# A change to a kernel

A Trainium2 kernel in raw Bass. Each change is traced through the code before it is run; then its result is given, and at the end why.

## The inputs

From the reference program:

~~~python
kernel_name = 'mk_flamingo_gated_d4_seqx_r8_63cf46'
~~~

The reference program's inputs, by name, type and shape:

~~~text
x: float32 [4, 256, 128]
ctx_1024: float32 [4, 1601, 128]
ctxb_2048x8: float32 [4, 1601, 8]
mask_1x1xSxS2_bk1: bool [1, 1, 256, 1601]
g_xattn: float32 [4]
g_ffn: float32 [4]
L0_xattn_Wq: float32 [128, 128]
L0_xattn_bq: float32 [128]
L0_xattn_Wk: float32 [128, 128]
L0_xattn_bk: float32 [128]
L0_xattn_Wv: float32 [128, 128]
L0_xattn_bv: float32 [128]
L0_xattn_Wo: float32 [128, 128]
L0_xattn_bo: float32 [128]
L0_ffn_W_fc: float32 [512, 128]
L0_ffn_ln_w: float32 [512]
L0_ffn_ln_b: float32 [512]
L0_ffn_W_proj: float32 [128, 512]
L1_xattn_q_w: float32 [128, 128]
L1_xattn_q_b: float32 [128]
L1_xattn_k_w: float32 [128, 128]
L1_xattn_k_b: float32 [128]
L1_xattn_v_w: float32 [128, 128]
L1_xattn_v_b: float32 [128]
L1_xattn_kg_w: float32 [128, 128]
L1_xattn_kg_b: float32 [128]
L1_xattn_vg_w: float32 [128, 128]
L1_xattn_vg_b: float32 [128]
L1_xattn_out_w: float32 [128, 128]
L1_xattn_out_b: float32 [128]
L1_xattn_gate: float32 []
L1_ffn_Wr: float32 [128, 8]
L1_ffn_W1: float32 [8, 128, 512]
L1_ffn_b1: float32 [8, 512]
L1_ffn_W2: float32 [8, 512, 128]
L1_ffn_b2: float32 [8, 128]
L2_xattn_wq: float32 [128, 128]
L2_xattn_wk: float32 [128, 128]
L2_xattn_wv: float32 [128, 128]
L2_xattn_wo: float32 [128, 128]
L2_ffn_w_freq_real: float32 [128, 128]
L2_ffn_w_freq_imag: float32 [128, 128]
L2_ffn_bias: float32 [128]
L3_xattn_Wq: float32 [128, 128]
L3_xattn_Wk: float32 [128, 128]
L3_xattn_Wv: float32 [128, 128]
L3_xattn_Wo: float32 [128, 128]
L3_ffn_gate_w: float32 [128, 8]
L3_ffn_gate_b: float32 [8]
L3_ffn_w1: float32 [8, 128, 256]
L3_ffn_b1: float32 [8, 256]
L3_ffn_w2: float32 [8, 256, 128]
L3_ffn_b2: float32 [8, 128]
~~~

## The kernel

This version passes the check below. Parts that the changes do not touch are left out, as marked.

~~~python
from contextlib import ExitStack
import concourse.bass as bass
from concourse import mybir
F32 = mybir.dt.float32
F16 = mybir.dt.float16
U8 = mybir.dt.uint8
ALU = mybir.AluOpType
ACT = mybir.ActivationFunctionType
AX = mybir.AxisListType
P = 128
B, S, D = 4, 256, 128
H, DH = 16, 8
S2 = 1601
TOK = B * S
NT = TOK // P
QT = S // P
HG = 4
UNITS = B * H // HG
PAUSE = 2
PAIRS = HG // 2
R = 32
KQ = 3 * DH
KM = KQ + 2
SCALE = 1.0 / DH ** 0.5
# ... lines 25 to 31 left out
LKT = S // P
VW = D
E1, HID0, HID1, HID3 = 8, 512, 512, 256
def chunk_cols(nk):
    if nk == S2:
        w = S2 // 4
        return [(0, w + 1, 2), (2 * w + 1, w, 2)]
    return [(0, nk, 1)]
# ... lines 40 to 44 left out
class Run:
    def __init__(self, index, layer, nk, mask, before):
        self.index, self.layer, self.nk, self.mask = index, layer, nk, mask
        self.ctx = {0: 0, 2: 1, 3: 2, 4: 3}.get(index)
        self.local = nk == S
        self.turn, self.ahead = (2, 9) if self.local else (3, 7)
        self.pause = 0 if self.local else PAUSE
        self.tail = 3 if self.local else 20
        self.chunks = chunk_cols(nk)
        self.kt = (nk + P - 1) // P
        self.fills = PAIRS * self.kt
        self.c = QT * HG * len(self.chunks)
        self.uses = self.c + 1
        self.banks = ring(2 * self.fills, 3)
        self.u0 = before.u0 + UNITS if before else 0
        self.use0 = before.use0 + UNITS * before.uses if before else 0
        self.fill0 = before.fill0 + UNITS * before.fills if before else 0
        self.step0 = before.step0 + UNITS * before.kt if before else 0
    def keys(self, s):
        return min(P, self.nk - s * P)
    def back(self, f):
        return next(d for d in range(1, 9) if self.banks[f - d] == self.banks[f])
    def use(self, n, k, first=False):
        return self.use0 + (k - (k > self.turn) if first else n * self.uses - 1 + k)
    def slot(self, par, k, first=False):
        return (k - (k > self.turn) if first else par + 1 + k) % 2
    def pieces(self, first=False):
        return [(k, None if k == self.turn else k - (k > self.turn)) for k in range(self.uses) if not (first and k == self.turn)]
def runs():
    out = []
    for layer, nk, mask in ((0, S2, False), (1, S, False), (1, S2, False), (2, S2, False), (3, S2, True)):
        out.append(Run(len(out), layer, nk, mask, out[-1] if out else None))
    return out
RUNS = runs()
LOCAL = 1
IN_DMAS = 16 * (1 + HG) // 2
FREE_SCORE, FREE_EXP, FREE_PT, FREE_PV = 2, 5, 2, 1
# ... lines 82 to 113 left out
def flamingo(nc, a, out, last=4.0):
    ctx = ExitStack()
    with ctx:
        def sb(name, shape, dt=F32):
            return ctx.enter_context(nc.sbuf_tensor(name, shape, dt))
        def sem(name):
            return ctx.enter_context(nc.semaphore(name))
# ... lines 121 to 137 left out
        v_all = sb("v_all", [P, B, KT, VW])
        v_loc = sb("v_loc", [P, B, LKT, VW])
        gate = sb("gate", [P, B, KT])
        gate_e = sb("gate_e", [P, B, KT])
        qf = sb("qf", [P, TOK])
        q1c = sb("q1c", [P, TOK], F16)
        q2c = sb("q2c", [P, TOK], F16)
        kp1 = [sb(f"kp1_{i}", [P, S2 + 1], F16) for i in range(2)]
        kp2 = [sb(f"kp2_{i}", [P, S2 + 1], F16) for i in range(2)]
        qp1 = [sb(f"qp1_{i}", [P, HG, S], F16) for i in range(2)]
        qp2 = [sb(f"qp2_{i}", [P, HG, S], F16) for i in range(2)]
        vg = [sb(f"vg_{i}", [P, KT, HG, R]) for i in range(2)]
        early_mem = [sb(f"early_{i}", [P, 2, HG, S]) for i in range(2)]
        pt = [m[:, 0, :, :] for m in early_mem]
        mx = [sb(f"mx_{i}", [P, QT * HG, 2]) for i in range(2)]
        nm = [sb(f"nm_{i}", [P, QT, HG]) for i in range(2)]
        nmc = [sb(f"nmc_{i}", [P, QT, HG]) for i in range(2)]
        m16 = [sb(f"m16_{i}", [P, QT, 2, HG], F16) for i in range(2)]
        ms = [sb(f"ms_{i}", [2 * HG, S], F16) for i in range(2)]
        mask01 = sb("mask01", [P, QT, S2], F16)
        mask_add = sb("mask_add", [P, QT, 4, S2 // 4 + 1], F16)
        o_all = sb("o_all", [P, UNITS, S])
        on = sb("on", [P, NT, D])
# ... lines 161 to 207 left out
        mask8 = kp1[1][:, 0:S2].bitcast(U8).rearrange("p (t n) -> p t n", t=QT)
        wfc_raw = kp1[0][:, 0:2 * HID0].bitcast(F32).rearrange("p (c d) -> p c d", d=D)
        wpr_raw = kp2[0][:, 0:2 * HID0].bitcast(F32)
        gate_in = kp2[1][:, 0:2 * B * KT * 8].bitcast(F32).rearrange("p (b k c) -> p b k c", b=B, k=KT)
# ... lines 212 to 217 left out
        pa = [ctx.enter_context(nc.psum_tensor(f"score_ring_{i}", [P, 2, 512], F32)) for i in range(2)]
        pe_ = [ctx.enter_context(nc.psum_tensor(f"exp_ring_{i}", [P, 512], F32)) for i in range(3)]
        po = ctx.enter_context(nc.psum_tensor("pv_bank", [P, 512], F32))
        PB = [pa[0][:, 0, :], pa[0][:, 1, :], pa[1][:, 0, :], pa[1][:, 1, :],
              pe_[0][:, :], pe_[1][:, :], pe_[2][:, :], po[:, :]]
        ctxT_d = dram("ctxT_d", [B, P, S2], F32)
        k_d = [dram(f"k_d{r.index}", [UNITS, P, r.nk], F16) for r in RUNS]
        q_d = [dram(f"q_d{l}", [UNITS, P, S], F16) for l in range(4)]
        ld_x, ld_w, ld_wt, ld_cols, ld_rows, ld_mask, ld_gate, ld_misc, ld_fc = [
            sem(n) for n in ("ld_x", "ld_w", "ld_wt", "ld_cols", "ld_rows", "ld_mask", "ld_gate", "ld_misc", "ld_fc")]
        consts = sem("consts")
        dconst = sem("dconst")
        padded0, padded = sem("padded0"), sem("padded")
        w_turned, w_kept = sem("w_turned"), sem("w_kept")
        prep_v = sem("prep_v")
        prep_a = sem("prep_a")
        prep_p = sem("prep_p")
        ctx_t, ctx_e = sem("ctx_t"), sem("ctx_e")
        prep_w, prep_p0, f_ve, f_rs, r_acc = [sem(n) for n in ("prep_w", "prep_p0", "f_ve", "f_rs", "r_acc")]
        ctx_in, ctx_out, c_ld, k_out, in1, in2, m_in, e_w = [
            [sem(f"{n}_{i}") for i in range(2)] for n in ("ctx_in", "ctx_out", "c_ld", "k_out", "in1", "in2", "m_in", "e_w")]
        ln_st, ln_mv, ln_ve, ln_rs, ln_xn, ln_t, ln_xt = [
            sem(n) for n in ("ln_st", "ln_mv", "ln_ve", "ln_rs", "ln_xn", "ln_t", "ln_xt")]
        q_ps, q_f, q_1, q_2, q_out = [sem(n) for n in ("q_ps", "q_f", "q_1", "q_2", "q_out")]
        k_ps, v_ps, k_1, k_2, v_ok = [sem(n) for n in ("k_ps", "v_ps", "k_1", "k_2", "v_ok")]
        lk_ps, lk_1, lk_2, lk_out, lv_ok = [sem(n) for n in ("lk_ps", "lk_1", "lk_2", "lk_out", "lv_ok")]
        score, score_free = sem("score"), sem("score_free")
        q_kept = sem("q_kept")
        mx_done, m_ok = sem("mx_done"), sem("m_ok")
        fill, exped = sem("fill"), sem("exped")
        pv, o_ok, vg_ok = sem("pv"), sem("o_ok"), sem("vg_ok")
        o_t, o_rec, o_inv, o_n, o_add, on_t, on_e, y_ps, y_t, x_ok = [
            sem(n) for n in ("o_t", "o_rec", "o_inv", "o_n", "o_add", "on_t", "on_e", "y_ps", "y_t", "x_ok")]
        f_up, f_act, f_st0, f_st, f_n, f_t, f_ht, f_dn, f_x = [
            sem(n) for n in ("f_up", "f_act", "f_st0", "f_st", "f_n", "f_t", "f_ht", "f_dn", "f_x")]
        r_ps, r_v, r_a, r_ct, r_cc, r_b = [sem(n) for n in ("r_ps", "r_v", "r_a", "r_ct", "r_cc", "r_b")]
        e_up, e_act, e_dn, e_acc, e_b = [sem(n) for n in ("e_up", "e_act", "e_dn", "e_acc", "e_b")]
        stored, passed, passed_sp = sem("stored"), sem("passed"), sem("passed_sp")
        block = ctx.enter_context(nc.Block())
        sq = lambda name: wsq[:, SQ[name], :]
        col = lambda name, k=0: cols[:, (COL[name] if name else ZCOL) + k:(COL[name] if name else ZCOL) + k + 1]
        row = lambda name, n: spread[:, ROW[name or "zero"]:ROW[name or "zero"] + n]
        over = lambda ap, n: ap.unsqueeze(1).broadcast_to([P, n, ap.shape[-1]])
        parts = [l for l in range(4) if l < last]
        ffns = [l for l in range(4) if l + 0.5 < last]
        done = [r for r in RUNS if r.layer in parts]
        LN_T, LN_X = NT, 2
        def ln_at(layer, ffn):
            return 2 * layer + ffn
        def bases(n):
            return 16 * n
        units = range(UNITS)
        @block.sync
        def _(sp):
# ... lines 272 to 281 left out
            sp.wait_ge(dconst, 3)
            for name, k in COLS:
                src = a[name]
                if len(src.shape) == 2:
                    src = src.rearrange("e (c p) -> (e c) p", p=P)
                else:
                    src = src.rearrange("(c p) -> c p", p=P)
                sp.dma_start(cols_raw[COL[name]:COL[name] + k, :], src).then_inc(ld_cols, 16)
            for name, k in ROWS:
                if name != "zero":
                    src = a[name]
                    src = src.rearrange("(a n) -> a n", a=1) if len(src.shape) == 1 else src
                    sp.dma_start(rows[0:1, ROW[name]:ROW[name] + k], src).then_inc(ld_rows, 16)
            ctx_load(1)
            for b in range(B):
# ... lines 297 to 308 left out
            def split_rows(dst, b, part):
                v = dst[4 * b:4 * b + 4].rearrange("g (i r) n -> (g i) r n", r=R)
                return v[:, DH * part:DH * part + DH, :]
            def constant_rows(r):
                for b in range(B):
                    sp.dma_start(k_d[r.index][4 * b:4 * b + 4].rearrange("g (i r) n -> (g i) r n", r=R)[:, KQ:R, :],
                                 one16[:, 0:r.nk]).then_inc(padded0, 16)
            def k_prep(r):
                g = r.ctx
                if r.layer == 0:
                    sp.wait_ge(dconst, 4)
                    constant_rows(r)
                    ctx_load(2)
                else:
                    for i in range(2):
                        sp.wait_ge(ctx_out[i], 16 * B // 2)
                    c_load(r, g, 0)
                    c_load(r, g, 1)
                q_store(r.layer)
                for b in range(B):
                    if r.layer == 0:
                        sp.wait_ge(ctx_e, 4 * b + 4)
# ... lines 331 to 339 stand in the diff
                sp.wait_ge(v_ps, 4 * (n - 1))
                sp.dma_start(ctxT[:, b % 2, :], ctxT_d[b]).then_inc(c_ld[b % 2], 16)
            def k_store(r, g, b):
                n = B * g + b
                sp.wait_ge(k_1, 4 * (n + 1))
                for part in (0, 2):
                    sp.dma_start(split_rows(k_d[r.index], b, part), k1c[:, b % 2, 0:S2]).then_inc(k_out[b % 2], 16)
                sp.wait_ge(k_2, 4 * (n + 1))
                sp.dma_start(split_rows(k_d[r.index], b, 1), k2c[:, b % 2, 0:S2]).then_inc(k_out[b % 2], 16)
# ... lines 349 to 381 stand in the diff
                    unit(2 * t + 2, 0)
                unit(UNITS - 3, 1)
                unit(UNITS - 2, 0, p1=False)
                unit(UNITS - 1, 1, p1=False, p2=False)
            def experts(l, which, w_up_d, w_dn_d, hid):
                cc = hid // P
                with sp.Fori(0, E1 // 2) as t:
                    for k in range(2):
                        sp.wait_ge(e_dn, FREE_HID + 2 * E1 * which + 2 * (2 * t + k) - 2)
                        sp.dma_start(w_up[k][:, 0:hid], w_up_d[2 * t + k]).then_inc(e_w[k], 16)
                        sp.dma_start(w_dn[k][:, 0:cc, :],
                                     w_dn_d[2 * t + k].rearrange("(c p) d -> p c d", p=P)).then_inc(e_w[k], 16)
            for l in parts:
# ... lines 395 to 412 stand in the diff
                if l in ffns and l == 3:
                    experts(l, 1, a["L3_ffn_w1"], a["L3_ffn_w2"], HID3)
            sp.wait_ge(x_ok, NT * len(parts) + NT * len(ffns))
            sp.dma_start(out.rearrange("b (t p) d -> p (b t) d", p=P), x[:, :, :]).then_inc(stored, 16)
            sp.wait_ge(stored, 16)
        @block.gpsimd
        def _(pool):
            pool.memset(ident[:, :], 0.0).then_inc(consts, 1)
            pool.memset(ident16[:, :], 0.0).then_inc(consts, 1)
            pool.memset(mask_eye[:, :], 0.0).then_inc(consts, 1)
            pool.memset(earlier[:, :, :], 1.0).then_inc(consts, 1)
            pool.wait_ge(consts, 4)
            for m, v in ((ident, 1.0), (ident16, 1.0), (mask_eye, -BIG)):
                pool.affine_select(out=m[:, :], in_=m[:, :], compare_op=ALU.not_equal, fill=v, base=0,
                                   pattern=[[-1, P]], channel_multiplier=1).then_inc(consts, 1)
            pool.affine_select(out=earlier[:, :, :], in_=earlier[:, :, :], compare_op=ALU.is_gt, fill=0.0, base=0,
                               pattern=[[1, E1], [-1, E1]], channel_multiplier=0).then_inc(consts, 1)
# ... lines 430 to 433 left out
            def weights(which):
                for i, (name, turned) in which:
                    dst = wraw[:, TURNED.index(i), :] if turned else wsq[:, i, :]
# ... lines 437 to 445 left out
            def local_store():
                pool.wait_ge(lk_2, 2)
                for b in range(B):
                    rows_ = k_d[LOCAL][4 * b:4 * b + 4].rearrange("g (i r) n -> (g i) r n", r=R)
                    for part, src in ((0, lk1), (2, lk1), (1, lk2)):
                        pool.dma_start(rows_[:, DH * part:DH * part + DH, :], src[:, b * S:b * S + S]
                                       ).then_inc(lk_out, 16)
# ... lines 453 to 459 left out
            def unit_v(r):
# ... lines 461 to 463 left out
                else:
                    pool.wait_ge(v_ok, 4 * B * (r.ctx + 1))
                def copy(b, g, par):
                    src = v[:, b, :, R * g:R * g + R].rearrange("p k (j d) -> p k j d", d=DH)
                    if r.layer == 0:
                        pool.tensor_tensor(vg[par][:, :, :, 0:DH], src,
                                           gate[:, b, :].unsqueeze(2).unsqueeze(3).broadcast_to([P, KT, HG, DH]),
                                           ALU.mult).then_inc(vg_ok, 1)
                    else:
                        pool.tensor_copy(vg[par][:, 0:r.kt, :, 0:DH], src).then_inc(vg_ok, 1)
                for g in range(2):
                    if r.u0:
                        pool.wait_ge(pv, FREE_PT + r.step0)
                    copy(0, g, g)
                for g in range(2, 4):
                    pool.wait_ge(pv, FREE_PT + r.step0 + (g - 1) * r.kt)
                    copy(0, g, g % 2)
                with pool.Fori(1, B) as b:
                    for g in range(4):
                        pool.wait_ge(pv, FREE_PT + r.step0 + (4 * b + g - 1) * r.kt)
# ... lines 484 to 489 stand in the diff
                    weights([w for w in enumerate(SQUARE) if w[1][1]])
                    pool.wait_ge(dconst, 4)
                    for r in RUNS[1:]:
                        for b in range(B):
                            pool.dma_start(
                                k_d[r.index][4 * b:4 * b + 4].rearrange("g (i r) n -> (g i) r n", r=R)[:, KQ:R, :],
                                one16[:, 0:r.nk]).then_inc(padded, 16)
                    pool.wait_ge(prep_v, 3)
                for r in done:
                    if r.layer == l:
                        unit_v(r)
                if l == 1:
                    pool.wait_ge(o_n, NT * 3)
                    pool.tensor_tensor(on[:, :, :], on[:, :, :], on_loc[:, :, :], ALU.add).then_inc(o_add, 1)
                if l in ffns:
                    norm(ln_at(l, 1))
                    if l in (1, 3):
# ... lines 507 to 517 left out
        def _(act):
            act.sem_inc(exped, FREE_EXP)
            act.sem_inc(o_ok, FREE_PV)
# ... lines 521 to 535 left out
            def weights():
# ... lines 537 to 541 left out
                act.wait_ge(prep_v, 1)
# ... lines 543 to 564 left out
            def k_split(r):
                g = r.ctx
                w = S2 // 4
                for b in range(B):
                    n = B * g + b
                    if r.layer == 0:
                        if b == 2:
                            weights()
                        if b:
                            ctx_turned(b)
                    if n >= 2:
                        act.wait_ge(k_out[b % 2], 48 * (n // 2))
                    for c in range(4):
                        lo = c * w + min(c, 1)
                        act.wait_ge(k_ps, 4 * n + c + 1)
                        act.activation(k1c[:, b % 2, lo:lo + w + (c == 0)], PB[c][:, 0:w + (c == 0)], ACT.Identity,
                                       bias=col(BK[r.index])).then_inc(k_1, 1)
            def q_split(l):
                for m in range(2):
                    act.wait_ge(q_f, 2 * l + m + 1)
                    if l:
                        act.wait_ge(q_out, 16 * 12 * l)
                    act.activation(q1c[:, m * 512:m * 512 + 512], qf[:, m * 512:m * 512 + 512], ACT.Copy
                                   ).then_inc(q_1, 1)
            def local_split():
                for m in range(2):
                    act.wait_ge(lk_ps, m + 1)
                    act.activation(lk1[:, m * 512:m * 512 + 512], PB[2 + m], ACT.Identity,
                                   bias=col(BK[LOCAL])).then_inc(lk_1, 1)
            def attention(r):
                def evac(n):
                    act.wait_ge(pv, FREE_PT + r.step0 + (n + 1) * r.kt)
                    act.activation(o_all[:, n, :], po[:, 0:S], ACT.Copy).then_inc(o_ok, 1)
                def unit(n, par, prev=True):
                    for s in range(r.kt):
                        g = (par * r.kt + s) % 2
                        rows_ = r.keys(s)
                        act.wait_ge(pv, FREE_PT - 1 + r.step0 + n * r.kt + s)
                        for h in range(PAIRS):
                            act.wait_ge(fill, r.fill0 + n * r.fills + PAIRS * s + h + 1)
                            bank = pe_[r.banks[par * r.fills + PAIRS * s + h]]
                            act.activation(pt[g][0:rows_, 2 * h:2 * h + 2, :],
                                           bank[0:rows_, :].rearrange("p (i q) -> p i q", q=S),
# ... lines 608 to 611 left out
                with act.Fori(0, UNITS // 2 - 1) as t:
                    unit(2 * t + 1, 1)
                    unit(2 * t + 2, 0)
                unit(UNITS - 1, 1)
                evac(UNITS - 1)
# ... lines 617 to 648 left out
            for l in parts:
# ... lines 650 to 653 left out
                for r in done:
                    if r.layer == l and not r.local:
                        k_split(r)
                for r in done:
                    if r.layer == l:
# ... lines 659 to 671 left out
        def _(dve):
            dve.memset(cols_raw[:, :], 0.0).then_inc(dconst, 1)
            dve.memset(rows[0:1, :], 0.0).then_inc(dconst, 1)
            dve.memset(gate_in[:, :, :, :], 0.0).then_inc(dconst, 1)
            dve.memset(one16[:, :], 1.0).then_inc(dconst, 1)
            dve.memset(v_all[:, :, FULL, :], 0.0).then_inc(dconst, 1)
            for m in qp1:
                dve.memset(m[:, :, :], 0.0).then_inc(dconst, 1)
            def weights():
                dve.wait_ge(dconst, 5)
                dve.wait_ge(ld_fc, 32)
                dve.tensor_reduce(wabs[:, 0:1], wfc_raw[:, :, :].rearrange("p c d -> p (c d)"), AX.X, ALU.add,
                                  apply_absolute_value=True).then_inc(prep_w, 1)
                dve.tensor_reduce(wabs[:, 1:2], wpr_raw[:, :], AX.X, ALU.add, apply_absolute_value=True).then_inc(prep_w, 1)
                dve.wait_ge(prep_p0, 1)
                half = 0.5 / (HID0 * D)
                dve.tensor_scalar(whalf[:, 0, :], PB[7][:, 0:2], half, 0.5e-6, ALU.mult, ALU.add).then_inc(prep_w, 1)
                dve.wait_ge(prep_w, 3)
                dve.tensor_scalar(whalf[:, 1, :], whalf[:, 0, :], -1.0, None, ALU.mult).then_inc(prep_w, 1)
                dve.wait_ge(prep_w, 4)
                for k, src in enumerate((wfc_raw[:, :, :].rearrange("p c d -> p (c d)"), wpr_raw[:, :])):
                    dve.tensor_scalar(tern[:, k, :], src, whalf[:, 0, k:k + 1], None, ALU.is_gt).then_inc(prep_w, 1)
                    dve.tensor_scalar(tern_neg[:, k, :], src, whalf[:, 1, k:k + 1], None, ALU.is_lt).then_inc(prep_w, 1)
                dve.wait_ge(prep_w, 8)
                for k in range(2):
                    dve.tensor_tensor(tern[:, k, :], tern[:, k, :], tern_neg[:, k, :], ALU.subtract).then_inc(prep_w, 1)
                dve.wait_ge(ld_gate, 32 * B)
                dve.tensor_reduce(gate[:, :, :], gate_in[:, :, :, :], AX.X, ALU.add, apply_absolute_value=True
                                  ).then_inc(prep_v, 1)
                dve.wait_ge(prep_a, 6)
                dve.tensor_scalar(gate_e[:, :, :], gate_e[:, :, :], 1.0, None, ALU.add).then_inc(prep_v, 1)
                dve.wait_ge(prep_v, 2)
                dve.reciprocal(gate[:, :, :], gate_e[:, :, :]).then_inc(prep_v, 1)
                dve.tensor_scalar(lgate[:, 1:2], lgate[:, 0:1], 1.0, None, ALU.add).then_inc(prep_v, 1)
                dve.wait_ge(prep_v, 4)
                dve.reciprocal(lgate[:, 0:1], lgate[:, 1:2]).then_inc(prep_v, 1)
                dve.wait_ge(prep_v, 5)
                dve.tensor_scalar(lgate[:, 2:3], lgate[:, 0:1], -1.0, 1.0, ALU.mult, ALU.add).then_inc(prep_v, 1)
                dve.wait_ge(ld_mask, 16)
                dve.tensor_copy(mask01[:, :, :], mask8[:, :, :]).then_inc(prep_v, 1)
                for c, (lo, w, nb) in enumerate(chunk_cols(S2)):
                    for z in range(nb):
                        at = lo + z * (S2 // 4)
                        dve.tensor_scalar(mask_add[:, :, 2 * c + z, 0:w], mask8[:, :, at:at + w], -BIG, None, ALU.mult
                                          ).then_inc(prep_v, 1)
                dve.wait_ge(prep_v, 11)
            dve.sem_inc(score_free, FREE_SCORE)
# ... lines 719 to 734 left out
            def k_split(r):
                g = r.ctx
                w = S2 // 4
                for b in range(B):
                    n = B * g + b
                    if r.layer == 0 and b == 2:
                        weights()
                    if n >= 2:
                        dve.wait_ge(k_out[b % 2], 48 * (n // 2))
                    for c in range(4):
# ... lines 745 to 747 left out
                        dve.scalar_tensor_tensor(out=k2c[:, b % 2, lo:hi], in0=PB[c][:, 0:hi - lo],
                                                 scalar=col(BK[r.index]), in1=k1c[:, b % 2, lo:hi],
                                                 op0=ALU.add, op1=ALU.subtract).then_inc(k_2, 1)
                    for c in range(4):
# ... lines 752 to 754 left out
                        dve.tensor_tensor(v_all[0:pr, b, 4 * c:4 * c + k, :],
                                          PB[4 + c][0:pr, 0:k * VW].rearrange("p (k d) -> p k d", k=k),
                                          row(BV[r.index], D)[0:pr].unsqueeze(1).broadcast_to([pr, k, D]),
                                          ALU.add).then_inc(v_ok, 1)
            def q_split(l):
                if l:
                    dve.wait_ge(q_2, 2 * l)
                for m in range(2):
                    sl = slice(m * 512, m * 512 + 512)
                    dve.wait_ge(q_ps, 2 * l + m + 1)
                    dve.tensor_scalar(qf[:, sl], PB[2 + m], col(BQ[l]), SCALE, ALU.add, ALU.mult).then_inc(q_f, 1)
                for m in range(2):
                    sl = slice(m * 512, m * 512 + 512)
                    dve.wait_ge(q_1, 2 * l + m + 1)
                    dve.tensor_tensor(q2c[:, sl], qf[:, sl], q1c[:, sl], ALU.subtract).then_inc(q_2, 1)
            def local_split():
                dve.wait_ge(padded, 16 * B * (len(RUNS) - 1))
                for m in range(2):
                    sl = slice(m * 512, m * 512 + 512)
                    dve.wait_ge(lk_1, m + 1)
                    dve.scalar_tensor_tensor(out=lk2[:, sl], in0=PB[2 + m], scalar=col(BK[LOCAL]),
                                             in1=lk1[:, sl], op0=ALU.add, op1=ALU.subtract).then_inc(lk_2, 1)
                for m in range(2):
                    dve.wait_ge(lk_ps, 3 + m)
                    dve.tensor_tensor(v_loc[:, 2 * m:2 * m + 2, :, :],
                                      PB[4 + m].rearrange("p (b k d) -> p b k d", b=2, k=2),
                                      row(BV[LOCAL], D).unsqueeze(1).unsqueeze(1).broadcast_to([P, 2, 2, D]),
                                      ALU.add).then_inc(lv_ok, 4)
            def attention(r):
                cpt = len(r.chunks)
                def piece(n, par, k, j, first):
                    qt, c, i = j // (cpt * HG), j // HG % cpt, j % HG
                    lo, w, nb = r.chunks[c]
                    src = pa[r.slot(par, k, first)][:, 0:nb, 0:w]
                    dst = mx[par][:, qt * HG + i, c:c + 1]
                    dve.wait_ge(score, r.use(n, k, first) + 1)
                    if r.mask:
                        dve.wait_ge(score_free, r.use(n, k, first) + (k != r.turn + 1))
                        dve.sem_inc(passed, 1)
                        dve.tensor_tensor_reduce(
                            out=masked[j % 2][:, :, 0:w], in0=src,
                            in1=mask_add[:, qt, 2 * c:2 * c + 2, 0:w],
                            scale=1.0, scalar=-3.0e38, op0=ALU.add, op1=ALU.max,
                            accum_out=dst).then_inc(score_free, 1)
                    else:
                        dve.tensor_reduce(dst, src, AX.XY, ALU.max).then_inc(score_free, 1)
                def split_maxima(n, par, first):
                    dve.wait_ge(score_free, FREE_SCORE + r.use(n, r.uses - 1, first) + 1)
                    dve.tensor_reduce(nm[par][:, :, :].rearrange("p q i -> p (q i)"), mx[par][:, :, 0:cpt], AX.X,
                                      ALU.max, negate=True).then_inc(mx_done, 1)
                    dve.wait_ge(mx_done, 2 * (r.u0 + n) + 1)
                    dve.tensor_scalar(nmc[par][:, :, :], nm[par][:, :, :], -MIN_MAX if r.mask else 3.0e38, None,
                                      ALU.min).then_inc(mx_done, 1)
                    dve.wait_ge(mx_done, 2 * (r.u0 + n) + 2)
                    dve.tensor_copy(m16[par][:, :, 0, :], nmc[par][:, :, :]).then_inc(m_ok, 1)
                    dve.wait_ge(m_ok, 2 * (r.u0 + n) + 1)
                    dve.tensor_tensor(m16[par][:, :, 1, :], nmc[par][:, :, :], m16[par][:, :, 0, :],
                                      ALU.subtract).then_inc(m_ok, 1)
                def keep_rows(par, slot, use):
                    dve.wait_ge(score, use + 1)
                    dve.tensor_copy(ms[par][:, :], pa[slot][:, 0, :].bitcast(F16)[0:2 * HG, 0:S]
                                    ).then_inc(score_free, 1)
                def unit(n, par, first=False):
                    for k, j in r.pieces(first):
                        if j is None:
# ... lines 820 to 823 left out
                    if r.local:
                        dve.wait_ge(fill, r.fill0 + (n - 1) * r.fills)
                    dve.tensor_copy(qp2[par][:, :, :], qp1[par][:, :, :]).then_inc(q_kept, 1)
                unit(0, 0, first=True)
                with dve.Fori(0, UNITS // 2 - 1) as t:
                    unit(2 * t + 1, 1)
                    unit(2 * t + 2, 0)
                unit(UNITS - 1, 1)
                keep_rows(1, 1, r.use0 + UNITS * r.uses - 1)
            def heads_out(r):
                dst = on_loc if r.local else on
                bank = lambda T: PB[T % 4].rearrange("p (h c) -> p h c", c=R)
                for m in range(0, NT, 4):
                    for T in range(m, m + 4):
                        dve.wait_ge(o_t, NT * r.index + T + 1)
                        dve.tensor_scalar(rec0[:, T, :], bank(T)[:, :, DH], TINY, None, ALU.max).then_inc(o_rec, 1)
                    dve.wait_ge(o_rec, NT * r.index + m + 4)
                    dve.reciprocal(rec[:, m:m + 4, :], rec0[:, m:m + 4, :]).then_inc(o_inv, 1)
                    dve.wait_ge(o_inv, 2 * r.index + m // 4 + 1)
                    coef = 1.0 if r.layer != 1 else lgate[:, 0:1] if r.local else lgate[:, 2:3]
                    for T in range(m, m + 4):
                        dve.scalar_tensor_tensor(
                            out=dst[:, T, :].rearrange("p (h d) -> p h d", d=DH), in0=bank(T)[:, :, 0:DH], scalar=coef,
                            in1=rec[:, T, :].unsqueeze(2).broadcast_to([P, H, DH]), op0=ALU.mult, op1=ALU.mult
                            ).then_inc(o_n, 1)
            def residual(s, bank_of, bias, gate_col, ready, at, then):
                for m in range(2):
# ... lines 851 to 857 left out
                    if then is not None:
# ... lines 859 to 940 left out
            def experts_out(which, s, gate_col, then):
                dve.wait_ge(e_acc, 8 + 4 * 2 * E1 * (which + 1))
                for m in range(2):
# ... lines 944 to 946 left out
                    if then is not None:
# ... lines 948 to 951 left out
            for l in parts:
# ... lines 953 to 956 left out
                for r in done:
                    if r.layer == l and not r.local:
                        k_split(r)
                for r in done:
                    if r.layer == l:
                        attention(r)
                        heads_out(r)
# ... lines 964 to 980 left out
        def _(pe):
# ... lines 982 to 1005 left out
            def weights():
# ... lines 1007 to 1013 left out
                pe.wait_ge(prep_w, 2)
                pe.matmul(PB[7][:, 0:2], ones[:, :], wabs[:, :], start=True, stop=True).then_inc(prep_p0, 1)
                pe.wait_ge(prep_w, 10)
# ... lines 1017 to 1038 left out
            def kv(r):
                g = r.ctx
                w = S2 // 4
                pe.wait_ge(q_f, 2 * (r.layer + 1))
                for b in range(B):
                    n = B * g + b
                    if r.layer == 0:
# ... lines 1046 to 1050 left out
                    else:
                        pe.wait_ge(c_ld[b % 2], 16 * ((n - B) // 2 + 1))
                    for c in range(4):
# ... lines 1054 to 1056 left out
                        pe.matmul(PB[c][:, 0:w + (c == 0)], sq(WK[r.index]), ctxT[:, b % 2, lo:lo + w + (c == 0)],
                                  start=True, stop=True).then_inc(k_ps, 1)
                    for c in range(4):
                        if b:
                            pe.wait_ge(v_ok, 4 * (n - 1) + c + 1)
                        for k in range(4 * c, min(4 * c + 4, KT)):
                            pr = P if k < FULL else TAIL
                            ins = pe.matmul(PB[4 + c][0:pr, (k % 4) * VW:(k % 4) * VW + VW],
                                            ctxT[:, b % 2, k * P:k * P + pr], sq(WV[r.index]), start=True, stop=True)
                        ins.then_inc(v_ps, 1)
                pe.wait_ge(k_2, 4 * B * (g + 1))
                pe.wait_ge(v_ok, 4 * B * (g + 1))
            def queries(l):
                for m in range(2):
                    pe.wait_ge(ln_xt, 2 * ln_at(l, 0) + m + 1)
                    pe.matmul(PB[2 + m], sq(WQ[l]), xnT[:, m * 512:m * 512 + 512], start=True, stop=True
                              ).then_inc(q_ps, 1)
            def local_kv():
                pe.wait_ge(q_f, 4)
                for m in range(2):
                    pe.matmul(PB[2 + m], sq(WK[LOCAL]), xnT[:, m * 512:m * 512 + 512], start=True, stop=True
                              ).then_inc(lk_ps, 1)
                for m in range(2):
                    for T in range(4 * m, 4 * m + 4):
                        ins = pe.matmul(PB[4 + m][:, (T % 4) * VW:(T % 4) * VW + VW], xnT[:, T * P:T * P + P],
                                        sq(WV[LOCAL]), start=True, stop=True)
# ... lines 1083 to 1085 left out
            def attention(r):
                cpt = len(r.chunks)
                def turn(par, slot, use):
                    pe.wait_ge(score_free, use + FREE_SCORE - 1)
                    for qt in range(QT):
                        ins = pe.transpose(pa[slot][:, 0, :].bitcast(F16)[0:2 * HG, qt * P:qt * P + P],
                                           m16[par][:, qt, :, :].rearrange("p a i -> p (a i)"), ident16[:, :])
                    ins.then_inc(score, 1)
                def piece(n, par, k, first=False):
                    use, slot = r.use(n, k, first), r.slot(par, k, first)
                    if k == r.turn:
                        pe.wait_ge(m_ok, 2 * (r.u0 + n))
# ... lines 1098 to 1100 left out
                    pe.wait_ge(score_free, use + FREE_SCORE - 1)
                    if k == 0:
                        pe.wait_ge(in1[par], IN_DMAS * (r.u0 + n - par + 2))
                    qt, c, i = j // (cpt * HG), j // HG % cpt, j % HG
                    lo, w, nb = r.chunks[c]
                    for z in range(nb):
                        at = lo + z * (S2 // 4)
                        ins = pe.matmul(pa[slot][:, z, 0:w], qp1[par][:, i, qt * P:qt * P + P],
                                        kp1[par][:, at:at + w], start=True, stop=True)
                    ins.then_inc(score, 1)
                def fills(n, par, s, h):
                    f = par * r.fills + PAIRS * s + h
                    pe.wait_ge(exped, FREE_EXP + r.fill0 + n * r.fills + PAIRS * s + h - r.back(f) + 1)
                    if s == 0 and h == 0:
                        pe.wait_ge(in2[par], 8 * (r.u0 + n - par + 2))
                        pe.wait_ge(m_in[par], 8 * (r.u0 + n - par + 2))
                    bank, rows_ = pe_[r.banks[f]], r.keys(s)
                    ins = pe.matmul(bank[0:rows_, :], kp2[par][:, s * P:s * P + rows_],
                                    qp2[par][:, 2 * h:2 * h + 2, :], start=True, stop=True, skip_group_check=r.mask)
                    if r.mask:
                        for qt in range(QT):
                            ins = pe.matmul(bank[0:rows_, :].rearrange("p (i q) -> p i q", q=S)[:, :, qt * P:qt * P + P],
# ... lines 1123 to 1125 left out
                    ins.then_inc(fill, 1)
                def product(n, par, s):
                    if s == 0:
                        pe.wait_ge(vg_ok, r.u0 + n + 1)
                        pe.wait_ge(o_ok, r.u0 + n + 1)
                    pe.wait_ge(exped, FREE_EXP + r.fill0 + n * r.fills + PAIRS * (s + 1))
                    g, rows_ = (par * r.kt + s) % 2, r.keys(s)
                    for j in range(HG):
                        ins = pe.matmul(po[R * j:R * j + R, 0:S], vg[par][0:rows_, s, j, :], pt[g][0:rows_, j, :],
                                        start=(s == 0), stop=(s == r.kt - 1))
                    ins.then_inc(pv, 1)
                def unit(n, par, prev=True, ahead="unit"):
                    todo = [(1, k) for k in range(r.ahead, r.uses)] if ahead else []
                    if ahead == "unit":
                        todo += [None] * r.pause + [(2, k) for k in range(r.ahead)]
                    elif ahead:
                        todo += [None]
                    total, given = len(todo), 0
                    if ahead == "rest":
                        total = len(todo) * r.fills // r.tail
                    for s in range(r.kt):
                        for h in range(PAIRS):
                            fills(n, par, s, h)
                            while given < min(len(todo), (PAIRS * s + h + 1) * total // r.fills):
                                if todo[given]:
                                    d, k = todo[given]
                                    piece(n + d, (par + d) % 2, k)
                                elif ahead == "rest" and PAIRS * s + h >= r.fills - 2:
                                    pe.wait_ge(m_ok, 2 * (r.u0 + UNITS))
                                    turn(1, 1, r.use0 + UNITS * r.uses - 1)
                                elif ahead == "rest":
                                    break
                                given += 1
                        if s:
# ... lines 1160 to 1165 stand in the diff
                    piece(1, 1, k)
                unit(0, 0, prev=False)
                with pe.Fori(0, UNITS // 2 - 2) as t:
                    unit(2 * t + 1, 1)
                    unit(2 * t + 2, 0)
                unit(UNITS - 3, 1)
# ... lines 1172 to 1189 stand in the diff
                for T in range(NT):
                    ins = pe.transpose(PB[4 + T // 4][:, (T % 4) * P:(T % 4) * P + P], on[:, T, :], ident[:, :])
                    if T % 4 == 3:
                        ins.then_inc(on_t, 1)
                for T in range(NT):
                    if T % 4 == 0:
                        pe.wait_ge(on_e, 2 * l + T // 4 + 1)
                    ins = pe.matmul(PB[6 + T // 4][:, (T % 4) * D:(T % 4) * D + D], onT[:, T * P:T * P + P],
                                    sq(WO[l]), start=True, stop=True)
                    if T % 4 == 3:
                        ins.then_inc(y_ps, 1)
            def ffn0():
                for T in range(NT):
                    if T % 4 == 0:
                        pe.wait_ge(ln_xt, 2 * ln_at(0, 1) + T // 4 + 1)
                    if T >= 4:
                        pe.wait_ge(f_act, T - 3)
# ... lines 1207 to 1265 left out
                            q = 2 * E1 * which + 2 * e + hf
                            pe.wait_ge(e_acc, 4 * q + 4)
                            pe.wait_ge(e_act, FREE_UP + act0 + e * 2 * cc + (hf + 1) * cc)
                            for T in range(4):
                                for c in range(cc):
                                    ins = pe.matmul(PB[4 + hf][:, T * D:T * D + D], hT[hf][:, c, T * P:T * P + P],
                                                    w_dn[k][:, c, :], start=(c == 0), stop=(c == cc - 1))
                            ins.then_inc(e_dn, 1)
            ctx_turn(0)
            spread_vectors()
            for l in parts:
                normT(ln_at(l, 0))
                queries(l)
                if l == 1:
                    local_kv()
                for r in done:
                    if r.layer == l and not r.local:
                        kv(r)
# ... lines 1284 to 1290 stand in the diff
                    if l == 0:
                        ffn0()
                    if l == 2:
                        ffn2()
                    if l in (1, 3):
                        route(l // 2, l)
                        experts(l // 2, HID1 if l == 1 else HID3)
_OUT = (B, S, D)
_NAMES = (["x", "ctx_1024", "ctxb_2048x8", "mask_1x1xSxS2_bk1"] + [n for n, _ in SQUARE] + [n for n, _ in COLS]
          + [n for n, _ in ROWS if n != "zero"]
          + ["L0_ffn_W_fc", "L0_ffn_W_proj", "L1_ffn_Wr", "L1_ffn_W1", "L1_ffn_W2", "L1_ffn_b2",
             "L2_ffn_w_freq_real", "L2_ffn_w_freq_imag", "L3_ffn_gate_w", "L3_ffn_w1", "L3_ffn_w2", "L3_ffn_b2"])
def kernel(last=4.0, **inputs):
    import numpy as np
    import concourse.bacc as bacc
    from concourse.bass_utils import run_bass_kernel_spmd
    nc = bacc.Bacc("TRN2", target_bir_lowering=False, num_devices=1)
# ... lines 1308 to 1320 left out
~~~

## The check

Each version is built for the chip and then run in the instruction-level simulator with its race detector on. The run must end, and the outputs must be finite and agree with the reference within bounds. A version can fail by a data race, a semaphore race, a deadlock, NaN or inf, wrong values, a read of memory that it has not written, or a refusal by the build. The simulator fills memory that was never written with NaN and refuses most reads of bytes that still belong to an earlier tile.

## Change 1, to the kernel above

~~~diff
--- before.py
+++ after.py
@@ -331,9 +331,20 @@
                         sp.dma_start(ctxT_d[b], ctxT[:, b % 2, :]).then_inc(ctx_out[b % 2], 16)
                         if b == 0:
                             ctx_load(3)
+                    elif b + 2 < B:
+                        c_load(r, g, b + 2)
                     k_store(r, g, b)
-                    if r.layer and b + 2 < B:
-                        c_load(r, g, b + 2)
+                    if b == 1:
+                        sp.wait_ge(q_out, 16 * 12 * (r.layer + 1))
+                        if r.layer == 0:
+                            sp.wait_ge(padded0, 16 * B)
+                            sp.wait_ge(dconst, 7)
+                        if r.layer == 1:
+                            sp.wait_ge(padded, 16 * B * (len(RUNS) - 1))
+                            sp.wait_ge(lk_out, 16 * 12)
+                        else:
+                            sp.wait_ge(k_out[0], 48 * (B // 2 * g + 1))
+                        loads_start(RUNS[LOCAL] if r.layer == 1 else r)
             def c_load(r, g, b):
                 n = B * g + b
                 sp.wait_ge(k_ps, 4 * (n - 1))
@@ -349,33 +360,36 @@
             def q_store(l):
                 sp.wait_ge(q_2, 2 * (l + 1))
                 for b in range(B):
-                    for part, src in ((0, q1c), (1, q1c), (2, q2c)):
+                    for part, src in ((0, q1c), (1, q1c), (2, q2c))[:2 if l else 3]:
                         sp.dma_start(split_rows(q_d[l], b, part), src[:, b * S:b * S + S]).then_inc(q_out, 16)
+            def pass1(r, n, par):
+                sp.dma_start(kp1[par][:, 0:r.nk], k_d[r.index][n]).then_inc(in1[par], 16)
+                for i in range(HG):
+                    sp.dma_start(qp1[par][R * i:R * i + KQ, i, :], q_d[r.layer][n, R * i:R * i + KQ, :]
+                                 ).then_inc(in1[par], 16)
+            def pass2(r, n, par):
+                sp.dma_start(kp2[par][:, 0:r.nk], k_d[r.index][n]).then_inc(in2[par], 16)
+            def loads_start(r):
+                pass1(r, 0, 0)
+                pass1(r, 1, 1)
+                if r.u0:
+                    sp.wait_ge(fill, r.fill0)
+                pass2(r, 0, 0)
             def loads(r):
-                kd, qd = k_d[r.index], q_d[r.layer]
-                def pass1(n, par):
-                    sp.dma_start(kp1[par][:, 0:r.nk], kd[n]).then_inc(in1[par], 16)
-                    for i in range(HG):
-                        sp.dma_start(qp1[par][R * i:R * i + KQ, i, :], qd[n, R * i:R * i + KQ, :]).then_inc(in1[par], 16)
-                def pass2(n, par):
-                    sp.dma_start(kp2[par][:, 0:r.nk], kd[n]).then_inc(in2[par], 16)
                 def maxima(n, par):
                     sp.dma_start(qp2[par][KQ:KQ + 2, :, :], ms[par][:, :]).then_inc(m_in[par], 16)
                 def unit(n, par, p1=True, p2=True, first=False):
                     sp.wait_ge(q_kept, r.u0 + n + 1)
                     sp.sem_inc(passed_sp, 1)
                     if p1:
-                        pass1(n + 2, par)
+                        pass1(r, n + 2, par)
                     sp.wait_ge(score_free, FREE_SCORE + (r.use(n + 1, r.turn) if p2 else
                                                          r.use0 + UNITS * r.uses - 1) + 1)
                     maxima(n, par)
                     if p2:
                         if not first:
                             sp.wait_ge(fill, r.fill0 + n * r.fills)
-                        pass2(n + 1, 1 - par)
-                pass1(0, 0)
-                pass1(1, 1)
-                pass2(0, 0)
+                        pass2(r, n + 1, 1 - par)
                 unit(0, 0, first=True)
                 with sp.Fori(0, (UNITS - 4) // 2) as t:
                     unit(2 * t + 1, 1)
@@ -395,18 +409,13 @@
                 for r in done:
                     if r.layer == l and not r.local:
                         k_prep(r)
-                sp.wait_ge(q_out, 16 * 12 * (l + 1))
-                if l == 0:
-                    sp.wait_ge(padded0, 16 * B)
-                    sp.wait_ge(dconst, 7)
-                if l == 1:
-                    sp.wait_ge(padded, 16 * B * (len(RUNS) - 1))
-                    sp.wait_ge(lk_out, 16 * 12)
                 for r in done:
                     if r.layer == l:
                         if not r.local:
                             for i in range(2):
                                 sp.wait_ge(k_out[i], 48 * (B // 2) * (r.ctx + 1))
+                            if r.layer == 1:
+                                loads_start(r)
                         loads(r)
                 if l in ffns and l == 1:
                     experts(l, 0, a["L1_ffn_W1"], a["L1_ffn_W2"], HID1)
@@ -484,6 +493,12 @@
                         copy(b, g, g % 2)
             for l in parts:
                 norm(ln_at(l, 0))
+                if l:
+                    pool.wait_ge(q_2, 2 * (l + 1))
+                    for b in range(B):
+                        pool.dma_start(
+                            q_d[l][4 * b:4 * b + 4].rearrange("g (i r) n -> (g i) r n", r=R)[:, 2 * DH:3 * DH, :],
+                            q2c[:, b * S:b * S + S]).then_inc(q_out, 16)
                 if l == 1:
                     local_store()
                 if l == 0:
@@ -1160,6 +1175,8 @@
                             product(n, par, s - 1)
                         elif prev:
                             product(n - 1, 1 - par, r.kt - 1)
+                        if ahead is None and s == r.kt // 2:
+                            heads_out(r, range(0, NT // 2))
                 for k, _ in r.pieces(first=True):
                     piece(0, 0, k, first=True)
                 for k in range(r.ahead):
@@ -1172,18 +1189,18 @@
                 unit(UNITS - 2, 0, ahead="rest")
                 unit(UNITS - 1, 1, ahead=None)
                 product(UNITS - 1, 1, r.kt - 1)
-            def heads_out(r):
-                for T in range(NT):
+            def heads_out(r, tiles):
+                if tiles[0] == 0:
+                    pe.wait_ge(score_free, FREE_SCORE + r.use0 + UNITS * r.uses)
+                pe.wait_ge(o_ok, FREE_PV + r.u0 + (tiles[-1] // QT + 1) * HG)
+                for T in tiles:
                     b, qt = T // QT, T % QT
-                    if T == 0:
-                        pe.wait_ge(o_ok, 1 + r.u0 + UNITS)
                     if T >= 4:
                         pe.wait_ge(o_n, NT * r.index + T - 3)
                     for g in range(HG):
                         ins = pe.transpose(PB[T % 4][:, g * P:g * P + P], o_all[:, HG * b + g, qt * P:qt * P + P],
                                            ident[:, :])
                     ins.then_inc(o_t, 1)
-                pe.wait_ge(o_n, NT * r.index + NT)
             def project(l):
                 if l == 1:
                     pe.wait_ge(o_add, 1)
@@ -1284,7 +1301,8 @@
                 for r in done:
                     if r.layer == l:
                         attention(r)
-                        heads_out(r)
+                        heads_out(r, range(NT // 2, NT))
+                        pe.wait_ge(o_n, NT * r.index + NT)
                 project(l)
                 if l in ffns:
                     normT(ln_at(l, 1))
~~~

### Trace

1. Hunks in order.
 - k_prep: `c_load(r, g, b + 2)` moves ahead of `k_store(r, g, b)`. At `b == 1`, waits on q_out, padded0/dconst, padded/lk_out or k_out[0] are followed by `loads_start`. This touches kp1[0], kp1[1], qp1[0], qp1[1], kp2[0], in1 and in2.
 - q_store: for l ≥ 1, sp issues 8 of the 12 DMAs. pass1 and pass2 move out of `loads`, and `loads_start` is new, with a wait on fill when `r.u0`.
 - Layer loop of sp: the q_out, padded and lk_out waits are removed there, and `loads_start(r)` is added for run 2.
 - pool: four DMAs of q2c into q_d[l] for l ≥ 1, incrementing q_out.
 - PE unit: `heads_out(r, range(0, NT // 2))` inside the last unit at `s == r.kt // 2`, using PB[0..3].
 - PE heads_out: takes tiles, with new waits on score_free and o_ok; the tail wait on o_n moves to the caller.

2. c_load order. For b = 0 with g = 1, n = 6. The load waits `k_ps >= 4 * (n - 1)` = 20 and `v_ps >= 20`, which is all of item n = 4, the last reader of ctxT slot 0. PE needs no k_store for item 4 itself: ACT and DVE wait k_out[0] ≥ 48 * 2 = 96 for n = 4, and those are the stores of items 0 and 2 in layer 0. No cycle arises from storing b after loading b + 2.

3. q_out from two issuers. In layer 1 the total goes from 192 to 384: sp adds 128 and pool 64. The waits are `16 * 12 * (l + 1)` on sp and `16 * 12 * l` on ACT, always the full sum. Pool starts layer 1's q2c DMAs only after `q_2 >= 4`; q_2's layer-1 items come after ACT's wait for 192. The full sum therefore cannot be met by a wrong subset. q2c is next written in q_split(l+1), whose `q_1` wait follows ACT's q_out wait. This closes.

4. loads_start in layer 0, by hand. Run 0 has ctx 0, so g = 0. At b = 1, sp runs k_store(r, 0, 1), which waits `k_1 >= 8` and `k_2 >= 8`. It then waits q_out ≥ 192, padded0 ≥ 64, dconst ≥ 7 and `k_out[0] >= 48 * (2 * 0 + 1)` = 48. Then pass1(r,0,0) writes `kp1[0][:, 0:1601]`, pass1(r,1,1) writes `kp1[1][:, 0:1601]`, and, as u0 = 0, pass2 writes `kp2[0][:, 0:1601]` with no wait on fill. The data source is sound: k_d[0] units 0 and 1 both lie in batch 0, whose three stores give k_out[0] = 48 and whose rows 24 to 31 come through padded0. The question is who else uses those three buffers at that time.

5. The aliases: `mask8 = kp1[1][:, 0:S2].bitcast(U8)`, `wfc_raw = kp1[0][:, 0:2 * HID0].bitcast(F32)`, `wpr_raw = kp2[0][:, 0:2 * HID0].bitcast(F32)`. mask8 covers 3202 bytes per partition of kp1[1], exactly what pass1(r,1,1) writes; wfc_raw and wpr_raw are the first 2048 bytes of kp1[0] and kp2[0].

6. When are they read? DVE k_split has `if r.layer == 0 and b == 2: weights()`. That call stands after the four `then_inc(k_2, 1)` of b = 1, which bring k_2 to 8, and before those of b = 2. Inside weights DVE runs tensor_reduce on wfc_raw and wpr_raw, then the `is_gt` and `is_lt` tests on both, then `tensor_copy(mask01[:, :, :], mask8[:, :, :])` and four tensor_scalar reads of mask8, the last raising prep_v to 11. All come after k_2 = 8 in DVE program order, and they also wait on prep_p0 from PE and prep_a from ACT.

7. Does any wait of step 4 carry the end of weights?
 - k_1 = 8 and k_2 = 8 are raised before weights starts.
 - q_out = 192 needs q_2 = 2, from q_split(0), and sp's own stores.
 - dconst comes from the memsets at DVE's head; padded0 is sp's own DMAs.
 - k_out[0] = 48 is batch 0's stores.
 - ctx_e ≥ 8 in the b = 1 pass of k_prep comes from ACT's work up to b = 1, while ACT's own weights call is at b = 2.

 None depends on prep_w or prep_v. The body of the k_prep loop is fully printed, so no unseen wait sits between k_store(1) and loads_start. Some sp lines before the layer loop are left out; nothing printed suggests a wait there for weights.

8. The old code was ordered: loads(run 0) came after `k_out[i] >= 48 * 2 * 1` = 96 for both i. That needs the stores of b = 2 and b = 3, which need k_2 ≥ 16, raised after weights on DVE. The new wait of 48 drops that link. DMA and VectorE are independent: the Trainium skill's overview page says engines synchronize only through semaphores and that unsynchronized access to one memory is a real hazard. The DMA writes of kp1[1], kp1[0] and kp2[0] are therefore unordered with DVE's reads of the mask and the raw weights.

9. Remaining loads. In layer 1, loads_start(RUNS[1]) follows lk_out ≥ 192 and the padded wait; no raw alias is alive by then. Its pass2 waits fill ≥ fill0, all fills of run 0. For run 2, loads_start comes after loads(run 1), whose unit(15) waits q_kept and the final score_free, and pass2 again waits fill. These close.

10. Early heads_out. At the last unit, T = 0..3 waits score_free ≥ 2 + use0 + 16 * uses, so every read of pa, keep_rows included, is done. o_ok ≥ 1 + u0 + 8 covers units 0 to 7, which are tiles 0 to 3. The writes go to PB[0..3], apart from po and the exp banks, so the open PV accumulation keeps its bank. DVE reaches heads_out after keep_rows, needing nothing later from PE. T = 4..7 waits `o_n >= NT * index + T - 3` before reusing a bank. No cycle.

11. Ranking. The unordered overwrite of mask8, wfc_raw and wpr_raw in layer 0 is met first and exists whatever the timing. Corrupted mask or ternary weights would be its consequence, but the race detector sees the access pair itself. The other places close. Forecast: a data race between sp's early loads and DVE's weights().

Verdict before the run: it fails with a data race (chance of passing: 4 in 100).

### Result

The version failed with a data race.

~~~text
RaceCondition: Single-core race (core 0)
WRITE(kp1_0) without proper synchronization with prior op READ(kp1_0) which is DVE instruction #57, but this WRITE is only synchronized with DVE instructions through #47. The current op is SDMA packets on HWDGE queue of SP (qSPDynamicHW) engines 0,1,2,3,4,5,6,7,8,9,10,11,12,13,14,15 (#69 on engine 0).
Prior Instruction I-4195 : DVE TensorScalarPtr out=[dt.float32@early_1_set+1024:[[2048, 128], [1, 512]]] in=[dt.float32@kp1_0_set:[[801, 128], [1, 512]], dt.float32@whalf_set+2:[[4, 128], [1, 1]]] op0=AluOpType.is_lt reverse0=False op1=AluOpType.bypass reverse1=False apply_transpose=False is_tensor_scalar_addr=False is_scalar_tensor_tensor=False is_tensor_tensor_scan=False negate_second_output=False  update:S[prep_w]++1
Current Instruction I-136 :  SP DMACopy wait:S[k_out_0]>=48 out=[dt.float16@kp1_0_set:[[1602, 128], [1, 1601]]] in=[dt.float16@k_d0_set:[[1601, 128], [1, 1601]]] queue=qSPDynamicHW mode=Copy oob_is_err=True cce_op=AluOpType.bypass single_packet=False ant_dge_precooked=True  update:S[in1_0]+=16
~~~

## Trying a fix

Steps 5 to 8 found this. DVE #57, the `is_lt` TensorScalarPtr, reads `wfc_raw` in kp1_0; the SP DMACopy waiting `k_out_0 >= 48` knows DVE only through #47. Before `loads_start`, layer 0 must wait for prep_v 11, which also covers `wpr_raw` and `mask8`.

~~~diff
--- before.py
+++ after.py
@@ -340,4 +340,5 @@
                             sp.wait_ge(padded0, 16 * B)
                             sp.wait_ge(dconst, 7)
+                            sp.wait_ge(prep_v, 11)
                         if r.layer == 1:
                             sp.wait_ge(padded, 16 * B * (len(RUNS) - 1))
~~~

The eleventh prep_v increment is on the last `mask_add` read of `mask8`, behind every raw-weight read on DVE, so all three early loads are ordered. The new risk is a deadlock: sp stops at b = 1 until weights() ends. The printed lines show ctx_load(3) and the stores of b = 0 and 1 already issued, so no cycle appears. A hidden alias or a later fault in the early heads_out remains possible. Chance of passing: 77 in 100.

The patched version stopped with an error in the simulator.

~~~text
RuntimeError: Attempt to update semaphore #152 q_out in software dma but it must start at 0 and instead its value is 208
~~~

### A second try, on top of the first

The run no longer reports the first try's race; another fault that it hid shows. The message says semaphore #152 q_out is updated by a software DMA at value 208, where such a semaphore must start at 0. Layer 0's `q_store` gives 12 × 16 = 192 on sp; one layer-1 DMA of sp makes 208 when the pool's new q2c DMA first increments q_out. The change's line `.then_inc(q_out, 16)` on pool set this off; step 3 checked only the sum. The pool DMAs need their own semaphore, as padded stands beside padded0. Then sp's count through layer l is 12 + 8l DMAs, the pool's 4l; ACT, before overwriting in layer l, needs 8l + 4 and 4(l − 1). Both printed waiters must take both counts.

~~~diff
--- before.py
+++ after.py
@@ -239,5 +239,5 @@
         ln_st, ln_mv, ln_ve, ln_rs, ln_xn, ln_t, ln_xt = [
             sem(n) for n in ("ln_st", "ln_mv", "ln_ve", "ln_rs", "ln_xn", "ln_t", "ln_xt")]
-        q_ps, q_f, q_1, q_2, q_out = [sem(n) for n in ("q_ps", "q_f", "q_1", "q_2", "q_out")]
+        q_ps, q_f, q_1, q_2, q_out, q_low = [sem(n) for n in ("q_ps", "q_f", "q_1", "q_2", "q_out", "q_low")]
         k_ps, v_ps, k_1, k_2, v_ok = [sem(n) for n in ("k_ps", "v_ps", "k_1", "k_2", "v_ok")]
         lk_ps, lk_1, lk_2, lk_out, lv_ok = [sem(n) for n in ("lk_ps", "lk_1", "lk_2", "lk_out", "lv_ok")]
@@ -336,5 +336,7 @@
                     k_store(r, g, b)
                     if b == 1:
-                        sp.wait_ge(q_out, 16 * 12 * (r.layer + 1))
+                        sp.wait_ge(q_out, 16 * (8 * r.layer + 12))
+                        if r.layer:
+                            sp.wait_ge(q_low, 16 * 4 * r.layer)
                         if r.layer == 0:
                             sp.wait_ge(padded0, 16 * B)
@@ -500,5 +502,5 @@
                         pool.dma_start(
                             q_d[l][4 * b:4 * b + 4].rearrange("g (i r) n -> (g i) r n", r=R)[:, 2 * DH:3 * DH, :],
-                            q2c[:, b * S:b * S + S]).then_inc(q_out, 16)
+                            q2c[:, b * S:b * S + S]).then_inc(q_low, 16)
                 if l == 1:
                     local_store()
@@ -600,5 +602,7 @@
                     act.wait_ge(q_f, 2 * l + m + 1)
                     if l:
-                        act.wait_ge(q_out, 16 * 12 * l)
+                        act.wait_ge(q_out, 16 * (8 * l + 4))
+                        if l > 1:
+                            act.wait_ge(q_low, 16 * 4 * (l - 1))
                     act.activation(q1c[:, m * 512:m * 512 + 512], qf[:, m * 512:m * 512 + 512], ACT.Copy
                                    ).then_inc(q_1, 1)
~~~

q_low starts at 0 and only the pool's DMAs raise it, so the refusal goes. The totals match: q_out 192, 320, 448, 576 and q_low 64, 128, 192 by layer. DVE's write of q2c still follows ACT's wait through q_1. The new risk is one more semaphore, and likely no left-out line waits on the old q_out totals. The early heads_out and later loads have not yet been reached by a passing run. Chance of passing: 76 in 100.

The patched version passed the check.

The race and the refused q_out update no longer stop the run; the patched version was not run on a chip. It cures both, but gives up overlap of layer 0's first loads with `weights()`. "Both printed waiters must take both counts" is false: sp's q_low wait already orders DVE's next q2c write, through the loads and scores that follow it, so ACT's is redundant. "checked only the sum" is false: step 3 also traced q2c's next write. The remark on old q_out totals guessed at left-out lines. The first try's "no cycle appears" rested on them too: where the loads counted by ld_fc, ld_gate and ld_mask are issued, and what raises prep_a, is not printed.

## Why change 1 failed

Before the change, the loads of run 0 started after both k_out semaphores reached 96. That needs k_2 = 16, raised after `weights()`, so the aliased buffers were protected without any wait that names them. The rule is that of the Trainium skill's overview: engines synchronize only through semaphores.

A chip is exposed too: the DMA can overwrite raw weights before DVE tests them. No run shown tests for wrong output there.

The second fault has its own rule, given by the second message: a semaphore that a software DMA updates must stand at 0 at its first such update. The Trainium skill's DMA page likewise asks for a dedicated semaphore that is 0 at first DMA use. Before the change q_out was raised by sp's DMAs alone.

The trace in hindsight. The forecast named the first fault, and steps 6 to 8 decided it. Step 6 is false in "they also wait on prep_p0 from PE and prep_a from ACT" as said of all the reads: the two `tensor_reduce` reads precede both waits, the `is_gt` and `is_lt` tests follow prep_p0 but precede the prep_a wait, and the mask reads follow both.

Step 3 is false in "This closes", and step 11 in "The other places close": the sums on q_out were complete, but the pool could not share it after sp's DMAs had raised it. The first run stopped before that point, so only the second showed it.

The patched version keeps the code of steps 9 and 10, and its pass bears them out under the check. Step 7 left open the left-out sp lines before the layer loop; the first message settles them, since it orders the load with DVE only through #47.

To carry over. When loads are moved earlier into buffers that also hold aliased setup data, find the last use, read or write, of every alias and check that a wait in front of the new load depends on the completion of that use, since the old wait may have carried it only indirectly. When a DMA is moved to the pool queue, give it a semaphore that only the pool's DMAs raise and that is still 0 at the first of them, recount each wait on the old one, and see that whatever needs the moved DMA to be done is ordered after the new one's full count.
